# A change to a kernel

A Trainium2 kernel in raw Bass. Each change is traced through the code before it is run; then its result is given, and at the end why.

## The inputs

The reference program's inputs, by name, type and shape:

~~~text
L0_attn_a_x: float32 [2, 2048, 256]
L0_attn_a_ln_w: float32 [2, 256]
L0_attn_a_ln_b: float32 [2, 256]
L0_attn_a_in_proj_w: float32 [2, 1024, 256]
L0_attn_a_conv_w: float32 [2, 512, 4]
L0_attn_a_conv_b: float32 [2, 512]
L0_attn_a_x_proj_w: float32 [2, 48, 512]
L0_attn_a_dt_proj_w: float32 [2, 512, 16]
L0_attn_a_dt_proj_b: float32 [2, 512]
L0_attn_a_A_log: float32 [2, 512, 16]
L0_attn_a_D_skip: float32 [2, 512]
L0_attn_a_out_proj_w: float32 [2, 256, 512]
L0_attn_a_norm_f_w: float32 [256]
L0_attn_a_norm_f_b: float32 [256]
L0_attn_b_W_qkv: float32 [256, 768]
L0_attn_b_b_qkv: float32 [768]
L0_attn_b_W_proj: float32 [256, 256]
L0_attn_b_b_proj: float32 [256]
L0_ffn_slot_init: float32 [64, 256]
L0_ffn_slot_scale: float32 [64, 1]
L0_ffn_w1: float32 [128, 512]
L0_ffn_b1: float32 [128]
L0_ffn_w2: float32 [64, 128]
L0_ffn_b2: float32 [64]
L0_ffn_gru_wih: float32 [768, 256]
L0_ffn_gru_whh: float32 [768, 256]
L0_ffn_gru_bih: float32 [768]
L0_ffn_gru_bhh: float32 [768]
L0_ffn_wv: float32 [256, 256]
L0_ffn_bv: float32 [256]
L0_ffn_wo: float32 [256, 256]
L0_ffn_bo: float32 [256]
L0_ffn_tau: float32 [1]
~~~

## The kernel

This version passes the check below. Parts that the changes do not touch are left out, as marked.

~~~python
from contextlib import ExitStack
import concourse.bass as bass
from concourse import mybir
F32 = mybir.dt.float32
BF16 = mybir.dt.bfloat16
ALU = mybir.AluOpType
ACT = mybir.ActivationFunctionType
AX = mybir.AxisListType.X
P = 128
D = 256
KT = D // P
TOK = 4096
# ... lines 13 to 15 left out
DI = 512
CT = DI // P
NS = 16
R = 16
DC = 4
T = 512
TB = T // P
CHUNKS = 4
BATCH = 2
HALF = 512
STEPS = BATCH * CHUNKS
ALL = LAYERS * STEPS
SG = 4
EW = P // SG
NG = NS // SG
QT = P // EW
EG = DI // EW
UNITS = NG * EG
QUADS = UNITS // QT
DEC = 4
RING = 12
LAG = 11
ON_POOL = (3, 7, 11)
PP = len(ON_POOL)
# ... lines 40 to 45 stand in the diff
K_CW = 0
K_CB = K_CW + CT * DC
K_DTB = K_CB + CT
K_LNW = K_DTB + CT
K_LNB = K_LNW + KT
K_ALL = K_LNB + KT
D_GATE = (62, 63, 4, 7)
D_RES = (13, 16)
D_STATS = (6, 6, 6, 10)
D_MEAN = 11
D_CONV = (27, 30, 37, 38)
D_DT = (43, 43)
D_B = 42
D_XT = (46, 47, 50, 54)
D_U = (46, 48, 51, 57)
A_Z = (5, 6, 9, 15)
A_SILU = 42
A_HALO = 42
# ... lines 64 to 80 left out
P_XT = (47, 48, 50, 53)
P_DTT = (47, 49, 51, 57)
# ... lines 83 to 99 left out
    def wait(self, n=None):
# ... lines 101 to 104 left out
def mamba(nc, x, r, weights, consts):
# ... lines 106 to 110 left out
    drow = nc.dram_tensor("dt_rows", [CT, QT, EW, T], F32, kind="Internal").ap()
    with ExitStack() as ctx:
# ... lines 113 to 118 left out
        WP = sb("w_xproj", [P, CT, XW])
        DTW = sb("w_dt", [XW, DI])
# ... lines 121 to 124 left out
        ident = sb("ident", [P, P])
        sely = sb("state_sum", [P, EW])
        dtr = sb("dt_rep", [P, EG, T])
        uT = sb("u_tok", [P, TB, DI])
        pr = sb("u_B", [P, 2, TB, EG, P])
        crep = sb("C_rep", [P, NG, T])
# ... lines 131 to 134 left out
        xc = sb("conv_out", [P, CT, T])
        hT = sb("h_feat", [P, KT, T])
        X = sb("x_tok", [P, TB, D])
        dbl = sb("dt_B_C", [XW, T])
        BT = sb("B_tok", [P, 2, TB, NS])
        carry = sb("h_carry", [P, UNITS])
        zero = sb("zero", [P, 1])
        rows = sb("residual", [P, TB, D])
        edge = sb("zeros", [P, CT, DC - 1])
        st = sb("ln_stats", [P, TB, 6])
        mv = sb("ln_meanvar", [P, TB, 2])
        ve = sb("ln_vareps", [P, TB])
        half = sb("minushalf", [P, TB])
        rs = sb("ln_rstd", [P, TB])
        nm = sb("ln_shift", [P, TB])
        x0 = pr[:, 1].rearrange("p a b c -> p (a b c)").rearrange("p (g i d) -> p g i d", g=STEPS, i=TB)
        st0 = h[:, 0, 0:6 * TB * STEPS].rearrange("p (g i c) -> p g i c", g=STEPS, i=TB)
        mv0 = h[:, 1, 0:2 * TB * STEPS].rearrange("p (g i c) -> p g i c", g=STEPS, i=TB)
        ve0 = h[:, 2, 0:TB * STEPS].rearrange("p (g i) -> p g i", g=STEPS)
        rs0 = h[:, 3, 0:TB * STEPS].rearrange("p (g i) -> p g i", g=STEPS)
        PS = ctx.enter_context(nc.psum_tensor("psum", [P, 8, HALF], F32))
        YB = 2
        PA_, PB_ = 6, 7
        dt = xs[:, :, DC - 1:]
# ... lines 159 to 165 stand in the diff
        dtr_ld = [sem(f"dt_rep_loaded{ct}") for ct in range(CT)]
        def at(eng, name, n):
            if n > 0:
# ... lines 169 to 174 stand in the diff
        steps = range(-1, ALL + 1)
        with nc.Block() as block:
            @block.sync
            def _(sp):
                sp.dma_start(x0[:, 0], xv[0]).then_inc(x0_ld[0], 16)
                sp.dma_start(ident[:], ident_in).then_inc(S["ident"], 16)
                sp.dma_start(K[:], small_in).then_inc(S["const"], 16)
                sp.dma_start(A[:], alog_in).then_inc(S["a_ld"], 16)
                sp.dma_start(WX[:], wx_in[0]).then_inc(S["w_x"], 16)
                sp.dma_start(x0[:, 1], xv[1]).then_inc(x0_ld[1], 16)
                sp.dma_start(TAPS[:], taps_in[0]).then_inc(S["w_taps"], 16)
                for g0 in range(2, STEPS):
                    sp.dma_start(x0[:, g0], xv[g0]).then_inc(x0_ld[g0], 16)
                sp.dma_start(WP[:], wp_in[0]).then_inc(S["w_p"], 16)
                sp.dma_start(DTW[:], dtw_in[0]).then_inc(S["w_dt"], 16)
                sp.dma_start(sely[:], sely_in).then_inc(S["sely"], 16)
# ... lines 191 to 196 left out
                def copies_of_C(p, ng):
                    at(sp, "hc", UNITS * (p - 1) + EG * (ng + 1))
                    for n in range(SG):
                        i = ng * SG + n
                        sp.dma_start(crep[EW * n:EW * (n + 1), ng], crow[i:i + 1].to_broadcast([EW, T])).then_inc(c_ld[ng], 16)
# ... lines 202 to 208 left out
                for s in steps:
                    p = s + 1
                    if 0 <= s < ALL:
                        at(sp, "hc", UNITS * s)
                        at(sp, "c_st", 16 * (s + 1))
                        for n in range(SG):
                            i = (NG - 1) * SG + n
                            sp.dma_start(crep[EW * n:EW * (n + 1), NG - 1], crow[i:i + 1].to_broadcast([EW, T]))\
                                .then_inc(c_ld[NG - 1], 16)
                    if s == STEPS - 1:
# ... lines 219 to 223 left out
                        sp.dma_start(WP[:], wp_in[1]).then_inc(S["w_p"], 16)
                        sp.dma_start(DTW[:], dtw_in[1]).then_inc(S["w_dt"], 16)
                    if s >= 1:
                        at(sp, "r_st", 16 * (s - 1))
                        sp.dma_start(rows[:], rv[(s - 1) % STEPS]).then_inc(S["r_ld"], 16)
                        at(sp, "res", 2 * s)
# ... lines 230 to 235 left out
                    if s == STEPS:
                        at(sp, "o_mm", 2 * STEPS)
                        sp.dma_start(WO[:], wo_in[1]).then_inc(S["w_o"], 16)
                    if p < ALL:
                        at(sp, "dbl", p + 1)
                        if s >= 0:
                            sp.wait_ge(c_ld[NG - 1], 16 * SG * (s + 1))
                        sp.dma_start(crow, dbl[R + NS:R + 2 * NS]).then_inc(S["c_st"], 16)
                        at(sp, "c_st", 16 * (p + 1))
                        for ng in range(NG - 2 if p else 1):
# ... lines 246 to 249 left out
                        if s >= 0:
                            sp.wait_ge(dtr_ld[CT - 1], 16 * SG * (s + 1))
# ... lines 252 to 254 left out
                        for ct in range(CT):
                            at(sp, "dt_st" if ct < 2 else "dt_st2", 16 * (p + 1))
                            at(sp, "decay", UNITS * s + UNITS - EG + QT * (ct + 1))
                            for n in range(SG):
                                sp.dma_start(dtr[EW * n:EW * (n + 1), QT * ct:QT * (ct + 1)],
# ... lines 260 to 264 left out
                            if ct == (0 if p else CT - 1):
                                copies_of_C(p, NG - 2)
                sp.wait_ge(S["r_st"], 16 * ALL)
            @block.vector
            def _(dve):
# ... lines 270 to 283 left out
                def raw_norm(g0):
                    dve.wait_ge(S["x0_rstd"], g0 + 1)
                    for i in range(TB):
                        dve.tensor_scalar(x0[:, g0, i], x0[:, g0, i], mv0[:, g0, i, 0:1], rs0[:, g0, i:i + 1], ALU.subtract,
                                          ALU.mult).then_inc(S["r0"], 1)
                def stats(p, i):
# ... lines 290 to 292 left out
                    elif i == 0:
# ... lines 294 to 296 left out
                def averages(p):
                    own = Chain(dve, S["stats"], p * 2 * TB, TB)
                    own.wait()
                    for i in range(TB):
                        own.add(dve.bn_aggr(mv[:, i], st[:, i]))
                def conv(p, ct):
                    at(dve, "conv_mm", CT * p + ct + 1)
                    if ct == 0:
                        at(dve, "skip_mm", CT * p)
                    dve.scalar_tensor_tensor(xc[:, ct], xs[:, ct, DC - 1:], kc(p, K_CW, ct * DC + DC - 1),
                                             PS[:, conv_bank(p, ct)], ALU.mult, ALU.add).then_inc(S["conv"], 1)
                def raw_dt(p, ct):
                    at(dve, "dt_mm", CT * p + ct + 1)
                    if ct == 0:
                        at(dve, "halo", p + 1)
                    dve.tensor_scalar(dt[:, ct], PS[:, PA_ + ct], kc(p, K_DTB, ct), None, ALU.add)\
# ... lines 313 to 332 stand in the diff
                    at(dve, "ysum", QUADS * s + QUADS - CT + ct + 1)
                    at(dve, "sz", s + 1)
                    if s + 1 < ALL:
                        at(dve, "dt_st", 16 * (s + 2))
                        at(dve, "dt_st2", 16 * (s + 2))
                    dve.tensor_tensor(g[:, ct], PS[:, YB + ct], sz[:, ct], ALU.mult).then_inc(S["gated"], 1)
                def residual(s, i):
                    if s < 0:
                        return
                    at(dve, "o_mm", 2 * s + i + 1)
                    at(dve, "r_ld", 16 * (s + 1))
                    b = last_bank(2 * i)
                    new = PS[:, b:b + 2, 0:D] if s == ALL - 1 else PS[:, PA_ + i].rearrange("p (i d) -> p i d", d=D)
                    dve.tensor_tensor(rows[:, 2 * i:2 * i + 2], new, rows[:, 2 * i:2 * i + 2], ALU.add).then_inc(S["res"], 1)
                def scan(s, k):
                    u = s * UNITS + k
                    at(dve, "decay", u + 1)
                    at(dve, "b", u + 1)
                    if k % QT == 0:
                        at(dve, "ysum", u // QT - RING // QT + 1)
                        if s % CHUNKS:
                            at(dve, "carry", u // QT - QUADS + 1)
                    first = carry[:, k:k + 1] if s % CHUNKS else zero[:]
                    dve.tensor_tensor_scan(h[:, slot(u)], dec[:, u % DEC], PS[:, u % 2], first, ALU.mult, ALU.add)\
                        .then_inc(S["scan"], 1)
                def last_outputs():
                    at(dve, "carry", ALL * QUADS)
                    dve.wait_ge(c_ld[NG - 1], 16 * SG * ALL)
                    for u in range(ALL * UNITS - LAST_V, ALL * UNITS):
                        dve.tensor_tensor(h[:, slot(u)], h[:, slot(u)], crep[:, NG - 1], ALU.mult).then_inc(S["hc_v"], 1)
# ... lines 363 to 365 left out
                for s in steps:
# ... lines 367 to 369 left out
                    for k in range(UNITS):
                        if 0 <= s < ALL:
                            scan(s, k)
# ... lines 373 to 382 left out
                                stats(p, n)
                        if k == D_MEAN:
                            averages(p)
                        if p == 0:
                            for n in range(len(D_RAW)):
                                if k == D_RAW[n]:
                                    raw_stats(n + 1)
                                    if n:
                                        raw_norm(n)
                            if k == D_RAW[-1]:
                                raw_norm(len(D_RAW))
                        for n in range(len(D_CONV)):
                            if k == D_CONV[n]:
                                conv(p, n)
                        for n in range(len(D_DT)):
                            if k == D_DT[n]:
# ... lines 399 to 409 stand in the diff
                act.wait_ge(S["const"], 16)
                act.wait_ge(S["a_ld"], 16)
                act.activation(A[:], A[:], ACT.Exp).then_inc(S["A_exp"], 1)
                act.wait_ge(S["A_exp"], 1)
                act.activation(A[:], A[:], ACT.Copy, scale=-1.0).then_inc(S["A"], 1)
                act.wait_ge(S["A"], 1)
                def normalise(p):
                    at(act, "nm", p + 1)
                    for i in range(TB):
                        act.activation(X[:, i], X[:, i] if p else x0[:, 0, i], ACT.Identity, bias=nm[:, i:i + 1], scale=rs[:, i:i + 1])\
                            .then_inc(S["xh"], 1)
                def features(p):
                    for kt in range(KT):
                        at(act, "tp", KT * p + kt + 1)
                        if kt == 0:
                            at(act, "z_mm", CT * p)
                        act.activation(hT[:, kt], PS[:, PA_ + kt], ACT.Identity, bias=kc(p, K_LNB, kt),
                                       scale=kc(p, K_LNW, kt)).then_inc(S["hT"], 1)
                def raw_x(p, ct):
                    at(act, "x_mm", CT * p + ct + 1)
                    if ct == 0:
                        at(act, "o_mm", 2 * (p - 1))
                        at(act, "uT", TB * p)
                        at(act, "dt_st", 16 * p)
                        at(act, "dt_st2", 16 * p)
                    act.activation(xs[:, ct, DC - 1:], PS[:, x_bank(p, ct)], ACT.Copy).then_inc(S["x_ev"], 1)
                def halo(p):
                    at(act, "conv", CT * (p + 1))
                    last = edge[:] if (p + 1) % CHUNKS == 0 else xs[:, :, T:]
# ... lines 439 to 446 stand in the diff
                        act.activation(sz[:], sz[:], ACT.Silu).then_inc(S["sz"], 1)
                def raw_z(s, ct):
                    at(act, "z_mm", CT * s + ct + 1)
                    at(act, "gated", CT * (s - 1) + ct + 1)
                    act.activation(sz[:, ct], PS[:, PA_ + ct % 2], ACT.Copy).then_inc(S["z_ev"], 1)
                def projected(p):
                    at(act, "xp_mm", p + 1)
                    at(act, "c_st", 16 * p)
                    at(act, "bt_mm", p)
                    act.activation(dbl[:], PS[0:XW, PA_], ACT.Copy).then_inc(S["dbl"], 1)
                def softplus(p):
                    at(act, "dt_raw", 2 * (p + 1))
                    act.activation(dt[:, 0:2], dt[:, 0:2], ACT.Softplus).then_inc(S["dt"], 1)
                    for ct in range(2, CT):
                        at(act, "dt_mm", CT * p + ct + 1)
                        act.activation(dt[:, ct], PS[:, PA_ + ct % 2], ACT.Softplus, bias=kc(p, K_DTB, ct))\
                            .then_inc(S["dt"], 1)
                def decay(s, k):
                    u = s * UNITS + k
                    if k < EG and k % QT == 0:
                        act.wait_ge(dtr_ld[k // QT], 16 * SG * (s + 1))
                    at(act, "scan", u - DEC + 1)
                    act.activation(dec[:, u % DEC], dtr[:, k % EG], ACT.Exp,
                                   scale=A[:, s // STEPS, k:k + 1]).then_inc(S["decay"], 1)
                def keep(q):
                    if not 0 <= q < ALL * QUADS:
                        return
                    at(act, "scan", QT * (q + 1))
                    k = QT * (q % QUADS)
                    act.activation(carry[:, k:k + QT], h[:, slot(QT * q):slot(QT * q) + QT, T - 1], ACT.Copy)\
                        .then_inc(S["carry"], 1)
                def product(f, j):
                    tb, n = j // SG, j % SG
                    p, ng = f // NG, f % NG
                    if j in FIRST_A:
                        at(act, "uT", TB * p + tb + 1)
                    if j == 0:
                        if f == 1:
                            act.wait_ge(S["r0_st"], 16 * STEPS)
                        at(act, "bt", p + 1)
                        at(act, "b", EG * (f - 1))
                    act.activation(pr[:, f % 2, tb, :, EW * n:EW * (n + 1)],
                                   uT[:, tb].rearrange("p (g e) -> p g e", e=EW), ACT.Copy,
                                   scale=BT[:, p % 2, tb, SG * ng + n:SG * ng + n + 1]).then_inc(S["prod_a"], 1)
                for s in steps:
                    p = s + 1
                    for k in range(UNITS):
                        if k % QT == 0:
                            keep((s * UNITS + k - 2 * QT) // QT)
# ... lines 496 to 510 stand in the diff
                            normalise(p)
                        if k == A_FEAT:
                            features(p)
                        for n in range(len(A_X)):
                            if k == A_X[n]:
                                raw_x(p, n)
                        if k == A_PROJ:
                            projected(p)
                        if k == A_SP:
                            softplus(p)
            @block.gpsimd
            def _(pool):
                pool.memset(half[:], -0.5).then_inc(S["half"], 1)
                pool.wait_ge(S["half"], 1)
                def raw_rstd(g0):
# ... lines 526 to 528 left out
                def rstd(p):
# ... lines 530 to 535 left out
                    pool.tensor_tensor(nm[:], mv[:, :, 0], rs[:], ALU.mult).then_inc(S["rs"], 1)
                    at(pool, "rs", 3 * p + 3)
                    pool.tensor_scalar(nm[:], nm[:], -1.0, None, ALU.mult).then_inc(S["nm"], 1)
                def product(f, j):
                    tb, n = j // SG, j % SG
                    p, ng = f // NG, f % NG
# ... lines 542 to 544 left out
                    at(pool, "uT", TB * p + tb + 1)
                    at(pool, "bt", p + 1)
                    at(pool, "b", EG * (f - 1))
                    pool.tensor_tensor(pr[:, f % 2, tb, :, EW * n:EW * (n + 1)],
                                       uT[:, tb].rearrange("p (g e) -> p g e", e=EW),
                                       BT[:, p % 2, tb, SG * ng + n:SG * ng + n + 1].rearrange("p (g e) -> p g e", e=1)
                                       .to_broadcast([P, EG, EW]), ALU.mult).then_inc(S["prod_p"], 1)
                def output(s, k):
                    u = s * UNITS + k
                    if k % QT == 0:
                        at(pool, "carry", u // QT + 1)
                    if k % EG == 0:
                        pool.wait_ge(c_ld[k // EG], 16 * SG * (s + 1))
                    pool.tensor_tensor(h[:, slot(u)], h[:, slot(u)], crep[:, k // EG], ALU.mult).then_inc(S["hc"], 1)
                for s in steps:
                    p = s + 1
                    for k in range(UNITS):
                        if 0 <= s < ALL and s * UNITS + k < ALL * UNITS - LAST_V:
                            output(s, k)
                        f = s * NG + k // EG + 1
                        for n in range(PP):
                            if 0 <= f < ALL * NG and k % EG == G_PROD[n]:
                                product(f, ON_POOL[n])
# ... lines 568 to 575 left out
            def _(pe):
                pe.wait_ge(S["ident"], 16)
                def to_features(p):
                    at(pe, "xh", TB * (p + 1))
                    at(pe, "z_ev", CT * p)
                    at(pe, "res", 2 * (p - 1))
                    for kt in range(KT):
                        for i in range(TB):
                            ins = pe.transpose(PS[:, PA_ + kt, i * P:(i + 1) * P], X[:, i, kt * P:(kt + 1) * P], ident[:])
# ... lines 585 to 588 left out
                def project_x(p, ct, kt):
                    if kt == 0:
# ... lines 591 to 593 left out
                        at(pe, "conv", CT * p + ct - 1 if ct >= 2 and p else 0)
# ... lines 595 to 597 left out
                def conv(p, ct, j):
                    if j == 1:
                        if ct == 0:
                            at(pe, "w_taps", 16 * (p // STEPS + 1))
                            at(pe, "halo", p)
                            pe.wait_ge(S["zero"], 3)
                        at(pe, "x_ev", CT * p + ct + 1)
# ... lines 605 to 608 left out
                def project_z(s, ct, kt):
                    if not 0 <= s < ALL:
                        return
                    if kt == 0:
                        if ct == 0:
                            at(pe, "w_z", 16 * (s // STEPS + 1))
                            at(pe, "uT", TB * (s + 1))
                        else:
                            at(pe, "z_ev", CT * s + ct - 1)
                    ins = project(PA_ + ct % 2, WZ, ct, kt)
                    if kt == KT - 1:
                        ins.then_inc(S["z_mm"], 1)
                def skip(s, ct):
                    if not 0 <= s < ALL:
                        return
                    if ct == 0:
                        at(pe, "w_skip", 16 * (s // STEPS + 1))
                    at(pe, "gated", CT * (s - 1) + ct + 1)
                    pe.matmul(PS[:, YB + ct], SKIP[:, ct], xc[:, ct], start=True, stop=False).then_inc(S["skip_mm"], 1)
                def project_dt_B_C(p, ct):
                    if ct == 0:
                        at(pe, "w_p", 16 * (p // STEPS + 1))
                    at(pe, "silu", CT * p + ct + 1)
                    ins = pe.matmul(PS[0:XW, PA_], WP[:, ct], xc[:, ct], start=(ct == 0), stop=(ct == CT - 1))
                    if ct == CT - 1:
                        ins.then_inc(S["xp_mm"], 1)
                def tok_B(p):
                    at(pe, "dbl", p + 1)
                    for tb in range(TB):
                        ins = pe.transpose(PS[:, PB_, tb * XW:(tb + 1) * XW], dbl[:, tb * P:(tb + 1) * P], ident[0:XW, 0:XW])
                    ins.then_inc(S["bt_mm"], 1)
                def raw_dt(p, ct):
                    if ct == 0:
                        at(pe, "w_dt", 16 * (p // STEPS + 1))
                        at(pe, "dbl", p + 1)
                    elif ct == 1:
                        at(pe, "bt", p + 1)
                    else:
                        at(pe, "dt_raw", 2 * p + ct - 1)
# ... lines 648 to 673 stand in the diff
                        ins = pe.transpose(PS[:, u % 2, tb * P:(tb + 1) * P], pr[:, f % 2, tb, eg], ident[:])
                    ins.then_inc(S["b"], 1)
                def states(s, j):
                    if not 0 <= s < ALL:
                        return
                    q0 = s * UNITS + QT * j
                    if q0 == 0:
                        pe.wait_ge(S["sely"], 16)
                    at(pe, "hc", min(q0 + QT, ALL * UNITS - LAST_V))
                    if q0 + QT == ALL * UNITS:
                        pe.wait_ge(S["hc_v"], LAST_V)
                    for q in range(QT):
                        ins = pe.matmul(PS[EW * q:EW * (q + 1), YB + j % CT], sely[:], h[:, slot(q0 + q)],
                                        start=False, stop=(j >= QUADS - CT))
                    ins.then_inc(S["ysum"], 1)
                def project_out(s, i, part):
                    if not 0 <= s < ALL:
                        return
                    if part == 0:
                        if i == 0:
                            at(pe, "w_o", 16 * (s // STEPS + 1))
                            at(pe, "gated", CT * (s + 1))
# ... lines 696 to 698 left out
                    for ct in range(2 * part, 2 * part + 2):
                        ins = pe.matmul(PS[:, PA_ + i // 2, i % 2 * D:(i % 2 + 1) * D], g[:, ct, i * P:(i + 1) * P],
                                        WO[:, ct], start=(ct == 0), stop=(ct == CT - 1))
                    if i % 2 and part:
                        ins.then_inc(S["o_mm"], 1)
                def last_out(ct):
                    at(pe, "gated", CT * (ALL - 1) + ct + 1)
                    if ct == 0:
                        at(pe, "z_ev", CT * ALL)
                        at(pe, "res", 2 * (ALL - 1))
                        at(pe, "scan", UNITS * ALL)
                    for i in range(TB):
                        ins = pe.matmul(PS[:, last_bank(i), 0:D], g[:, ct, i * P:(i + 1) * P], WO[:, ct], start=(ct == 0),
                                        stop=(ct == CT - 1))
                        if ct == CT - 1 and i % 2:
                            ins.then_inc(S["o_mm"], 1)
                def warm(n):
                    for _ in range(n):
                        pe.transpose(PS[:, YB, 0:P], ident[:], ident[:])
# ... lines 718 to 726 left out
                for s in steps:
# ... lines 728 to 731 left out
                    for k in range(UNITS):
# ... lines 733 to 746 left out
                        if p >= ALL:
                            continue
                        if k == P_FEAT:
                            to_features(p)
                        for n in range(CT * KT):
                            if k == P_X[n]:
                                project_x(p, n // KT, n % KT)
                        for n in range(CT * (DC - 1)):
                            if k == P_CONV[n]:
                                conv(p, n // (DC - 1), n % (DC - 1) + 1)
                        for n in range(CT):
                            if k == P_PROJ[n]:
                                project_dt_B_C(p, n)
                        if k == P_B:
                            tok_B(p)
# ... lines 762 to 772 stand in the diff
HD = 128
TOPK = 8
F_W1 = 0
F_W2 = F_W1 + 2 * KT * HD
F_B1 = F_W2 + SL
F_SI = F_B1 + 1
F_SC = F_SI + D
F_TAU = F_SC + 1
F_B2 = F_TAU + 1
F_ALL = F_B2 + SL
U_IH = 0
U_HH = U_IH + KT * 3 * D
U_WV = U_HH + KT * 3 * D
U_WO = U_WV + KT * D
U_BV = U_WO + KT * D
U_ALL = U_BV + KT * P
# ... lines 789 to 792 left out
def slots(nc, tag, keep, gru_pack, rows, out=None, normed=None, loads=None):
# ... lines 794 to 811 left out
    with ExitStack() as ctx:
# ... lines 813 to 820 left out
        W, ident, S0, S0T, c1, rt, b2 = keep.W, keep.ident, keep.S0, keep.S0T, keep.c1, keep.rt, keep.b2
# ... lines 822 to 851 left out
        PS = ctx.enter_context(nc.psum_tensor(tag + "psum", [P, 8, HALF], F32))
        names = ("ident w_ld u_ld n_ld half const ones slots s_tp s_feat mean c_mm c1 rt b2 stats ve rs nm rn comb x_b x_v xa xn xn_p tp "
                 "xnT h_mm hT l_mm lg top shift rest ex mask es alpha a_tp aT slot_mm ws gi a_ld a_st a_ve a_rs a_xn g_tp giT pre_mm pre wvo_mm wvo "
                 "rz_mm n_mm rz_s n1 n2 n_t S1 s1_tp S1T so_mm SVo o_mm y stored").split()
        signals = Signals(nc)
        S = {n: signals.add(tag + n) for n in names}
        x_ld = [signals.add(f"{tag}x_loaded{g}") for g in range(G + 1)]
        r_ld = [signals.add(f"{tag}r_loaded{g}") for g in range(G + 1 if normed else 0)]
        with nc.Block() as block:
            @block.sync
            def _(sp):
                if normed:
# ... lines 864 to 870 left out
                    sp.dma_start(ident[:], ident_in).then_inc(S["ident"], 16)
# ... lines 872 to 891 left out
            def _(pool):
# ... lines 893 to 896 left out
                def rstd(n):
# ... lines 898 to 900 left out
                    pool.tensor_tensor(nm[:, n], gm[:, n], rs[:, n], ALU.mult).then_inc(S["nm"], 1)
# ... lines 902 to 908 left out
                def late_rstd():
# ... lines 910 to 913 left out
                    pool.tensor_tensor(keep.nm[:, t], keep.gm[:, t], keep.rs[:, t], ALU.mult).then_inc(S["nm"], 1)
                def attention_rows():
# ... lines 916 to 918 left out
                    for i in range(CH):
                        pool.tensor_scalar(keep.xn[:, i], xa[:, i], keep.mv[:, i, 0:1], keep.rs[:, i:i + 1], ALU.subtract, ALU.mult)\
                            .then_inc(S["a_xn"], 1)
                def norm_x(g):
# ... lines 923 to 925 left out
                    elif g == G - 1:
                        pool.wait_ge(S["nm"], 1)
                    for i in range(HG_, TG):
                        pool.tensor_scalar(xn[:, TG * g + i, 0:D], xa[:, TG * g + i], rs[:, n, i:i + 1], nm[:, n, i:i + 1],
                                           ALU.mult, ALU.add).then_inc(S["xn_p"], 1)
# ... lines 931 to 945 left out
            def _(dve):
                dve.memset(eps[:], EPS).then_inc(S["const"], 1)
                dve.memset(minus[:], -1.0).then_inc(S["const"], 1)
                def moments(n, src, g, loaded):
# ... lines 950 to 960 left out
                    dve.tensor_tensor(gm[:, n], mv[:, n, :, 0], minus[:], ALU.mult)
# ... lines 962 to 972 left out
                def combine(g):
                    if normed and g < G:
# ... lines 975 to 978 left out
                        dve.tensor_tensor(rr[:, t], rr[:, t], wb[:, 0:1].to_broadcast([P, TG, D]), ALU.mult)\
# ... lines 980 to 988 left out
                def top_k(g):
                    dve.wait_ge(S["l_mm"], g + 1)
                    dve.scalar_tensor_tensor(lg[:, g], PS[:, 6].rearrange("p (i s) -> p i s", s=SL), rt[:, 3:4],
                                             b2[:].rearrange("p (i s) -> p i s", i=1).to_broadcast([P, TG, SL]),
                                             ALU.mult, ALU.add).then_inc(S["lg"], 1)
# ... lines 994 to 1004 left out
                def weigh(g):
                    dve.wait_ge(S["rest"], TG * (g + 1))
                    dve.wait_ge(S["ex"], 2 * g + 1)
                    dve.scalar_tensor_tensor(al[:, g], lg[:, g], NEG, al[:, g], ALU.is_equal, ALU.mult).then_inc(S["mask"], 1)
# ... lines 1009 to 1014 left out
                    dve.tensor_tensor(al[:, g], al[:, g],
                                      es[:, g, 1].rearrange("p (i o) -> p i o", o=1).to_broadcast([P, TG, SL]),
                                      ALU.mult).then_inc(S["alpha"], 1)
                def late_moments():
# ... lines 1019 to 1024 left out
                    dve.tensor_scalar(keep.gm[:, t], keep.mv[:, t, 0], -1.0, None, ALU.mult)
                    dve.tensor_scalar(keep.ve[:, t], keep.mv[:, t, 1], EPS, None, ALU.add).then_inc(S["ve"], 1)
                dve.wait_ge(S["const"], 2)
                if normed:
# ... lines 1029 to 1031 left out
                    dve.tensor_scalar(S0[:], W[:, F_SI:F_SI + D], W[:, F_SC:F_SC + 1], None, ALU.mult).then_inc(S["slots"], 1)
                    dve.tensor_scalar(rt[:, 0:1], W[:, F_TAU:F_TAU + 1], -1.0, None, ALU.mult).then_inc(S["rt"], 1)
# ... lines 1034 to 1041 left out
                    dve.tensor_scalar(b2[:], W[:, F_B2:F_B2 + SL], rt[:, 3:4], None, ALU.mult).then_inc(S["b2"], 1)
# ... lines 1043 to 1045 left out
                    dve.tensor_scalar(mean[:], mean[:], 1.0 / SL, None, ALU.mult).then_inc(S["mean"], 1)
# ... lines 1047 to 1067 left out
                dve.tensor_scalar(gi[:], PS[:, 7, 0:D], ws[:, 1:2], None, ALU.mult).then_inc(S["gi"], 1)
                dve.wait_ge(S["rz_s"], 1)
                dve.wait_ge(S["pre"], 1)
                dve.tensor_tensor(hn[:, 1], hb[:, 0], rz[:, 0:D], ALU.mult).then_inc(S["n1"], 1)
# ... lines 1072 to 1077 left out
                dve.tensor_tensor(hn[:, 0], hn[:, 0], rz[:, D:], ALU.mult).then_inc(S["S1"], 1)
# ... lines 1079 to 1083 left out
                for m in range(NT // HG_):
                    four = xa[:, HG_ * m:HG_ * (m + 1)].rearrange("p (j i) d -> p i j d", i=2)
                    for i in range(2):
                        dve.wait_ge(S["o_mm"], 2 * m + i + 1)
# ... lines 1088 to 1100 left out
            def _(act):
# ... lines 1102 to 1118 left out
                def features(g):
                    if g < G:
                        for hf in range(2):
# ... lines 1122 to 1124 left out
                            for kt in range(KT):
                                act.activation(xnT[:, g % 2, kt, hf * HALF:(hf + 1) * HALF], PS[:, 2 * hf + kt], ACT.Copy)\
# ... lines 1127 to 1140 left out
                if normed:
                    norm_r(0)
                    act.wait_ge(S["s_tp"], 1)
                    act.activation(S0T[:].rearrange("p k s -> p (k s)"), PS[:, 4, 0:KT * P], ACT.Copy).then_inc(S["s_feat"], 1)
# ... lines 1145 to 1148 left out
                for g in range(G):
# ... lines 1150 to 1156 left out
                    if g == PREP:
                        act.wait_ge(S["pre_mm"], 1)
                        act.activation(hb[:].rearrange("p a d -> p (a d)"), PS[:, 7], ACT.Copy).then_inc(S["pre"], 1)
                    if g == PREP + 1:
                        act.wait_ge(S["wvo_mm"], 1)
                        act.activation(wvo[:].rearrange("p k d -> p (k d)"), PS[:, 7], ACT.Copy).then_inc(S["wvo"], 1)
                exponents(G - 1)
                for n in range(G):
                    g = ORDER[n]
                    act.wait_ge(S["a_tp"], n + 1)
                    act.activation(aT[:, HG_ * g:HG_ * (g + 1)].rearrange("p i t -> p (i t)"), PS[:, 4 + n % 2], ACT.Copy)\
                        .then_inc(S["aT"], 1)
                act.wait_ge(S["g_tp"], 1)
                act.activation(giT[:].rearrange("p k s -> p (k s)"), PS[:, 3, 0:KT * P], ACT.Copy).then_inc(S["giT"], 1)
# ... lines 1171 to 1175 left out
                for b in range(BATCH):
                    act.activation(S1T[:, b].rearrange("p k (i s) -> p k i s", s=SL),
                                   PS[:, 4, 0:KT * P].rearrange("p (k o s) -> p k o s", o=BATCH, s=SL)[:, :, b:b + 1]
                                   .to_broadcast([P, KT, 2, SL]), ACT.Copy).then_inc(S["S1T"], 1)
            @block.tensor
            def _(pe):
                def features(g):
                    if g >= G:
                        return
                    for hf in range(2):
# ... lines 1186 to 1191 left out
                        for i in range(HG_):
                            for kt in range(KT):
                                ins = pe.transpose(PS[:, 2 * hf + kt, i * P:(i + 1) * P],
                                                   xn[:, TG * g + HG_ * hf + i, kt * P:(kt + 1) * P], ident[:])
# ... lines 1196 to 1218 left out
                def gather(n):
                    for j in range(BATCH):
# ... lines 1221 to 1224 left out
                        for i in range(HG_):
                            ins = pe.transpose(PS[:, 4 + j, i * P:(i + 1) * P],
                                               al[:, g, 2 * i:2 * i + 2].rearrange("p i s -> p (i s)"), ident[:])
# ... lines 1228 to 1234 left out
                def warm(n):
                    for _ in range(n):
                        pe.transpose(PS[:, 1, 0:P], ident[:], ident[:])
# ... lines 1238 to 1268 left out
                if normed:
                    pe.wait_ge(S["ident"], 16)
                    pe.wait_ge(S["w_ld"], 16)
                    pe.wait_ge(S["slots"], 1)
                    for kt in range(KT):
                        ins = pe.transpose(PS[:, 4, kt * P:(kt + 1) * P], S0[:, kt * P:(kt + 1) * P], ident[:])
# ... lines 1275 to 1303 left out
                for kt in range(KT):
                    ins = pe.transpose(PS[:, 3, kt * P:(kt + 1) * P], gi[:, kt * P:(kt + 1) * P], ident[:])
# ... lines 1306 to 1318 left out
                for kt in range(KT):
                    ins = pe.transpose(PS[:, 4, kt * P:(kt + 1) * P], S1[:, kt * P:(kt + 1) * P], ident[:])
# ... lines 1321 to 1331 left out
                for m in range(NT // HG_):
# ... lines 1333 to 1336 left out
                    for j in range(2):
                        for i in range(2):
# ... lines 1339 to 1341 left out
                            if j:
                                ins.then_inc(S["o_mm"], 1)
# ... lines 1344 to 1359 left out
class Kept:
    def __init__(self, nc, ctx):
# ... lines 1362 to 1366 left out
        self.ident = sb("ident", [P, P])
# ... lines 1368 to 1386 left out
def attention(nc, keep):
# ... lines 1388 to 1399 left out
    with ExitStack() as ctx:
# ... lines 1401 to 1406 left out
        W, ident, identb, mask, xa, xn, V0, V1 = (keep.AW, keep.ident, keep.identb, keep.mask, keep.x, keep.xn, keep.V0,
# ... lines 1408 to 1413 left out
        pr = sb("probs", [P, 4, 4, P])
# ... lines 1415 to 1418 left out
        PS = ctx.enter_context(nc.psum_tensor("a_psum", [P, 8, HALF], F32))
        names = ("half init zero qS ve rs xn xb dve tp xnT q_mm q k_mm k kh v_mm v v0 s_mm max shift exp p_tp pT av rc y "
                 "y_tp yT o_mm o o_st o_mv o_ve o_rs o_nm").split()
        signals = Signals(nc)
        S = {n: signals.add("a_" + n) for n in names}
# ... lines 1424 to 1440 left out
        with nc.Block() as block:
# ... lines 1442 to 1456 left out
            def _(pool):
# ... lines 1458 to 1463 left out
                def normalise(s):
# ... lines 1465 to 1470 left out
                    for i in range(TG):
                        pool.tensor_scalar(xn[:, i], xa[:, TG * s + i], mv[:, i, 0:1], rs[:, i:i + 1], ALU.subtract, ALU.mult)\
# ... lines 1473 to 1480 left out
                def out_rstd(c):
# ... lines 1482 to 1485 left out
                    pool.tensor_tensor(keep.nm[:, t], keep.gm[:, t], keep.rs[:, t], ALU.mult).then_inc(S["o_nm"], 1)
# ... lines 1487 to 1521 left out
            def _(dve):
# ... lines 1523 to 1535 left out
                def out_variance(c):
# ... lines 1537 to 1541 left out
                    dve.tensor_scalar(keep.gm[:, t], keep.mv[:, t, 0], -1.0, None, ALU.mult)
# ... lines 1543 to 1552 left out
                def finish(J):
# ... lines 1554 to 1559 left out
                    dve.tensor_tensor(y[:, J % 2].rearrange("p (h d) -> p h d", h=NH), o3[:, :, 0:HW],
                                      rc[:, J % 2].rearrange("p (h o) -> p h o", o=1).to_broadcast([P, NH, HW]),
                                      ALU.mult).then_inc(S["y"], 1)
                def add(J):
                    dve.wait_ge(S["o_mm"], J + 1)
# ... lines 1565 to 1570 left out
                for n in range(LAST + 1):
                    if n < NU:
# ... lines 1573 to 1578 left out
                        dve.tensor_tensor(pr[:, n % 4], PS[:, n % 2].rearrange("p (h t) -> p h t", h=4),
# ... lines 1580 to 1594 left out
                    elif s:
# ... lines 1596 to 1600 left out
            def _(act):
                def evacuate(s, m):
                    if m < 2:
# ... lines 1604 to 1606 left out
                        act.activation(xnT[:, m], bank(s, m), ACT.Copy).then_inc(S["xnT"], 1)
                    elif m < 4:
# ... lines 1609 to 1627 left out
                for n in range(LAST + 1):
                    if n % 2 == 0 and 2 <= n < NU + 2:
                        for m in range(n - 2, n):
# ... lines 1631 to 1633 left out
                            act.activation(pT[:, m % 3].rearrange("p h t -> p (h t)"), PS[:, 2 + m % 2], ACT.Copy)\
                                .then_inc(S["pT"], 1)
                    if n < NU:
                        act.wait_ge(S["shift"], n + 1)
                        act.activation(pr[:, n % 4], pr[:, n % 4], ACT.Exp, scale=SCALE).then_inc(S["exp"], 1)
                    if tile_at(n, YT) is not None:
                        J = tile_at(n, YT)
                        act.wait_ge(S["y_tp"], J + 1)
                        if J >= 2:
                            act.wait_ge(S["o_mm"], J - 1)
                        act.activation(yT[:, J % 2].rearrange("p k t -> p (k t)"), PS[:, 6, 0:D], ACT.Copy)\
# ... lines 1645 to 1649 left out
            def _(pe):
                def free(s, m):
# ... lines 1652 to 1654 left out
                    elif s == 1 and m == 0:
                        pe.wait_ge(S["v"], 2)
                    elif m == 0:
                        if s:
                            pe.wait_ge(S["v"], 2 * s)
                    elif m <= 2:
                        pe.wait_ge(S["xnT"], KT * s + m)
                    elif m <= 4:
                        pe.wait_ge(S["q"], KT * s + m - 2)
                    elif m <= 6:
# ... lines 1665 to 1667 left out
                def prepare(s, m):
                    free(s, m)
                    if m < 2:
                        for i in range(TG):
                            if m == 0 and s:
                                pe.wait_ge(S["xn"], (s - 1) * TG + i + 1)
                            ins = pe.transpose(bank(s, m)[:, i * P:(i + 1) * P], xn[:, i, m * P:(m + 1) * P], ident[:])
                        ins.then_inc(S["tp"], 1)
                    elif m < 6:
# ... lines 1677 to 1714 left out
                def transp(n):
# ... lines 1716 to 1718 left out
                    for i in range(4):
                        ins = pe.transpose(PS[:, 2 + n % 2, i * P:(i + 1) * P], pr[:, n % 4, i], ident[:])
# ... lines 1721 to 1737 left out
                def y_transp(J):
# ... lines 1739 to 1741 left out
                    for kt in range(KT):
                        ins = pe.transpose(PS[:, 6, kt * P:(kt + 1) * P], y[:, J % 2, kt * P:(kt + 1) * P], ident[:])
                    ins.then_inc(S["y_tp"], 1)
                def project(J):
# ... lines 1746 to 1749 left out
                    ins.then_inc(S["o_mm"], 1)
# ... lines 1751 to 1769 left out
def hybrid(nc, x, norm_w, w_x, w_z, w_out, w_xproj, w_dt, skip, taps, small, a_log, ident, state_sum, slot_first, slot_gru, slot_rows,
           attn_pack, attn_mask, ident_bf16, out):
    r = nc.dram_tensor("mamba_residual", [TOK, D], F32, kind="Internal").ap()
    mamba(nc, x, r, (w_x, w_z, w_out, w_xproj, w_dt, skip, taps, small, a_log), (ident, state_sum))
    with ExitStack() as ctx:
        keep = Kept(nc, ctx)
        slots(nc, "f1_", keep, slot_gru, slot_rows, normed=(x, r, norm_w), loads=(slot_first, ident, attn_pack, ident_bf16, attn_mask))
        attention(nc, keep)
        slots(nc, "f2_", keep, slot_gru, slot_rows, out=out)
def mamba_layout(np, a):
# ... lines 1780 to 1782 left out
    for l in range(LAYERS):
# ... lines 1784 to 1787 left out
        wp.append(np.pad(f("x_proj_w")[l].T.reshape(CT, P, R + 2 * NS).transpose(1, 0, 2),
                         ((0, 0), (0, 0), (0, XW - R - 2 * NS))))
# ... lines 1790 to 1798 left out
        alog.append(f("A_log")[l].reshape(EG, EW, NG, SG).transpose(3, 1, 2, 0).reshape(P, UNITS))
    dt_w = np.zeros((LAYERS, XW, DI), f("dt_proj_w").dtype)
    dt_w[:, :R] = f("dt_proj_w").transpose(0, 2, 1)
    state_sum = (np.arange(P)[:, None] % EW == np.arange(EW)[None]).astype(np.float32)
# ... lines 1803 to 1828 left out
def kernel(**inputs):
# ... lines 1830 to 1839 left out
    ident = np.eye(P, dtype=np.float32)
    norm_w = np.stack([np.broadcast_to(np.asarray(inputs["L0_attn_a_norm_f_" + n]), (P, D)) for n in "wb"], 1)
    given = dict(x=x.reshape(TOK, D), norm_w=norm_w, **mamba_weights, ident=ident, state_sum=state_sum, slot_first=slot_first,
                 slot_gru=slot_gru, slot_rows=slot_rows, attn_pack=attn_pack, attn_mask=attn_mask.astype(bf16), ident_bf16=ident.astype(bf16))
# ... lines 1844 to 1852 left out
~~~

## The check

Each version is built for the chip and then run in the instruction-level simulator with its race detector on. The run must end, and the outputs must be finite and agree with the reference within bounds. A version can fail by a data race, a semaphore race, a deadlock, NaN or inf, wrong values, a read of memory that it has not written, or a refusal by the build. The simulator fills memory that was never written with NaN and refuses most reads of bytes that still belong to an earlier tile.

## Change 1, to the kernel above

~~~diff
--- before.py
+++ after.py
@@ -40,6 +40,8 @@
 PA = NG * TB - PP
 FIRST_A = [min(j for j in range(SG * tb, SG * tb + SG) if j not in ON_POOL) for tb in range(TB)]
 LAST_V = 3
+ON_DVE = (2, 6, 10, 14)
+PV = len(ON_DVE)
 AFTER_P = [sum(j < SG * (tb + 1) for j in ON_POOL) for tb in range(TB)]
 AFTER_A = [SG * (tb + 1) - n for tb, n in enumerate(AFTER_P)]
 XW = 64
@@ -159,7 +161,7 @@
         g = dt
         names = ("x0_stats x0_var x0_rstd r0 r0_st const ident a_ld sely zero x_ld r_ld r_st c_st dt_st dt_st2 w_x w_z w_o w_p w_dt w_skip w_taps A_exp A half stats rs nm xh tp hT x_mm "
                  "x_ev conv_mm conv halo xp_mm dbl silu z_mm z_ev sz dt_mm dt_raw dt bt_mm bt xcT_mm xcT dtT_mm uT skip_mm decay "
-                 "b scan carry hc hc_v ysum prod_a prod_p gated o_mm res").split()
+                 "b scan carry hc hc_v ysum prod_a prod_p prod_v gated o_mm res").split()
         S = {n: sem(n) for n in names}
         c_ld = [sem(f"C_loaded{n}") for n in range(NG)]
         x0_ld = [sem(f"x0_loaded{g}") for g in range(STEPS)]
@@ -169,6 +171,8 @@
                 eng.wait_ge(S[name], n)
         x_bank = lambda p, ct: PA_ + ct % 2 if p else ct
         conv_bank = lambda p, ct: PA_ + ct % 2 if p else CT + ct
+        xt_bank = lambda p, tb: PB_ if p else YB + tb
+        dtt_bank = lambda p, tb: PA_ if p else (0, 1, PA_, PB_)[tb]
         kc = lambda p, base, i, n=1: K[:, p // STEPS, base + i:base + i + n]
         last_bank = lambda i: PA_ + i if i < 2 else i - 2
         slot = lambda u: u % RING
@@ -313,20 +317,26 @@
                         .then_inc(S["dt_raw"], 1)
                 def tok_B(p):
                     at(dve, "bt_mm", p + 1)
-                    at(dve, "prod_a", PA * NG * (p - 1))
+                    at(dve, "prod_a", PA * NG * (p - 1) - PV)
                     at(dve, "prod_p", PP * NG * (p - 1))
                     dve.tensor_copy(BT[:, p % 2], PS[:, PB_, 0:TB * XW].rearrange("p (i c) -> p i c", i=TB)[:, :, R:R + NS])\
                         .then_inc(S["bt"], 1)
                 def tok_x(p, tb):
                     at(dve, "xcT_mm", TB * p + tb + 1)
                     if p:
-                        at(dve, "prod_a", PA * (NG * p - 1) + AFTER_A[tb])
+                        at(dve, "prod_a", PA * (NG * p - 1) + AFTER_A[tb] - PV)
                         at(dve, "prod_p", PP * (NG * p - 1) + AFTER_P[tb])
-                    dve.tensor_copy(uT[:, tb], PS[:, PB_]).then_inc(S["xcT"], 1)
+                    dve.tensor_copy(uT[:, tb], PS[:, xt_bank(p, tb)]).then_inc(S["xcT"], 1)
                 def tok_u(p, tb):
                     at(dve, "dtT_mm", TB * p + tb + 1)
                     dve.wait_ge(S["xcT"], TB * p + tb + 1)
-                    dve.tensor_tensor(uT[:, tb], PS[:, PA_], uT[:, tb], ALU.mult).then_inc(S["uT"], 1)
+                    dve.tensor_tensor(uT[:, tb], PS[:, dtt_bank(p, tb)], uT[:, tb], ALU.mult).then_inc(S["uT"], 1)
+                def first_product(j):
+                    tb, n = j // SG, j % SG
+                    at(dve, "uT", tb + 1)
+                    at(dve, "bt", 1)
+                    dve.tensor_scalar(pr[:, 0, tb, :, EW * n:EW * (n + 1)], uT[:, tb].rearrange("p (g e) -> p g e", e=EW),
+                                      BT[:, 0, tb, n:n + 1], None, ALU.mult).then_inc(S["prod_v"], 1)
                 def gate(s, ct):
                     if not 0 <= s < ALL:
                         return
@@ -399,11 +409,18 @@
                                 raw_dt(p, n)
                         if k == D_B:
                             tok_B(p)
+                        if p == 0 and k == D_XT[0]:
+                            for n in range(TB):
+                                tok_x(p, n)
+                            for n in range(TB):
+                                tok_u(p, n)
+                            for j in ON_DVE:
+                                first_product(j)
                         for n in range(len(D_XT)):
-                            if k == D_XT[n]:
+                            if p and k == D_XT[n]:
                                 tok_x(p, n)
                         for n in range(len(D_U)):
-                            if k == D_U[n]:
+                            if p and k == D_U[n]:
                                 tok_u(p, n)
             @block.scalar
             def _(act):
@@ -439,8 +456,8 @@
                     act.activation(xs[:, :, 0:DC - 1], last, ACT.Copy).then_inc(S["halo"], 1)
                 def silus(s):
                     if s + 1 < ALL:
-                        at(act, "conv", CT * (s + 2))
                         for ct in range(CT):
+                            at(act, "conv", CT * (s + 1) + ct + 1)
                             act.activation(xc[:, ct], xc[:, ct], ACT.Silu, bias=kc(s + 1, K_CB, ct)).then_inc(S["silu"], 1)
                     if s >= 0:
                         at(act, "z_ev", CT * (s + 1))
@@ -496,15 +513,17 @@
                         if 0 <= s < ALL:
                             decay(s, k)
                         f, j = s * NG + k // EG + 1, k % EG
-                        if 0 <= f < ALL * NG and j not in ON_POOL:
+                        if 0 <= f < ALL * NG and j not in ON_POOL and (f or j not in ON_DVE):
                             product(f, j)
                         for n in range(len(A_Z)):
                             if 0 <= s < ALL and k == A_Z[n]:
                                 raw_z(s, n)
-                        if k == A_HALO and p < ALL:
+                        if k == A_HALO and 0 < p < ALL:
                             halo(p)
                         if s < ALL and k == A_SILU:
                             silus(s)
+                        if k == A_HALO and p == 0:
+                            halo(0)
                         if p >= ALL:
                             continue
                         if k == A_NORM:
@@ -648,26 +667,32 @@
                     pe.matmul(PS[:, PA_ + ct % 2], DTW[:, ct * P:(ct + 1) * P], dbl[:], start=True, stop=True)\
                         .then_inc(S["dt_mm"], 1)
                 def tok_x(p, tb):
-                    if tb == 0:
+                    if p == 0:
+                        at(pe, "silu", CT)
+                        at(pe, "conv", CT)
+                        at(pe, "x_ev", CT)
+                    elif tb == 0:
                         at(pe, "dt", 3 * (p + 1))
                     else:
                         at(pe, "xcT", TB * p + tb)
                     for ct in range(CT):
-                        ins = pe.transpose(PS[:, PB_, ct * P:(ct + 1) * P], xc[:, ct, tb * P:(tb + 1) * P], ident[:])
+                        ins = pe.transpose(PS[:, xt_bank(p, tb), ct * P:(ct + 1) * P], xc[:, ct, tb * P:(tb + 1) * P], ident[:])
                     ins.then_inc(S["xcT_mm"], 1)
                 def tok_dt(p, tb):
                     if tb == 0:
                         at(pe, "dt", 3 * (p + 1))
-                    else:
+                    elif p:
                         at(pe, "uT", TB * p + tb)
                     for ct in range(CT):
-                        ins = pe.transpose(PS[:, PA_, ct * P:(ct + 1) * P], dt[:, ct, tb * P:(tb + 1) * P], ident[:])
+                        ins = pe.transpose(PS[:, dtt_bank(p, tb), ct * P:(ct + 1) * P], dt[:, ct, tb * P:(tb + 1) * P], ident[:])
                     ins.then_inc(S["dtT_mm"], 1)
                 def inject(s, k):
                     u = s * UNITS + k
                     f, eg = s * NG + k // EG, k % EG
                     if eg == 0:
-                        at(pe, "prod_a", PA * (f + 1))
+                        at(pe, "prod_a", PA * (f + 1) - PV)
+                        if f == 0:
+                            at(pe, "prod_v", PV)
                         at(pe, "prod_p", PP * (f + 1))
                     at(pe, "scan", u - 1)
                     for tb in range(TB):
@@ -762,11 +787,16 @@
                         for n in range(len(P_DT)):
                             if k == P_DT[n]:
                                 raw_dt(p, n)
+                        if p == 0 and k == P_XT[0]:
+                            for n in range(TB):
+                                tok_x(p, n)
+                            for n in range(TB):
+                                tok_dt(p, n)
                         for n in range(len(P_XT)):
-                            if k == P_XT[n]:
+                            if p and k == P_XT[n]:
                                 tok_x(p, n)
                         for n in range(len(P_DTT)):
-                            if k == P_DTT[n]:
+                            if p and k == P_DTT[n]:
                                 tok_dt(p, n)
         signals.clear()
 SL = 64
~~~

### Trace

1. Hunks in order.
- Constants: `ON_DVE = (2, 6, 10, 14)`, `PV = 4`.
- A semaphore `prod_v`.
- `xt_bank` (p=0: banks 2..5, else 7) and `dtt_bank` (p=0: banks 0, 1, 6, 7, else 6).
- Vector: `prod_a` thresholds lose `PV`; `tok_x`/`tok_u` use the new banks; `first_product` writes `pr[:, 0]`.
- Vector schedule: at p=0, k=46, four `tok_x`, four `tok_u`, four products.
- Scalar: `silus` waits on `conv` per ct; product f=0 skips `ON_DVE`; `halo(0)` moves after `silus(-1)`.
- Tensor: `tok_x(0)` waits on `silu`, `conv`, `x_ev`; `tok_dt(0)` drops the `uT` wait; `inject` gets `prod_a - PV` and `prod_v`; at k=47 all `tok_x(0)`, then all `tok_dt(0)`.

2. `prod_a` counts. PA = 4*4-3 = 13. For f=0 ScalarE now does 0,1,4,5,8,9,12,13,15, nine products, so 13-4 = 9. After f the total is 13(f+1)-4.
- `inject` f=0 waits for 9, f=1 for 22, f=31 for 412: all exact.
- `tok_B`: p=1 gives -4, and `at` skips it (BT[:, 1] is then unused); p=2 gives 52-4 = 48, exactly f=0..3.
- `tok_x`: p=1 gives 39+AFTER_A-4 = 35+AFTER_A, with f=0..2 totalling 35.

AFTER_A applies to f=3, where all 13 remain on ScalarE. The counts agree.

3. Do the skipped products carry a wait that later ones need? `FIRST_A` is the lowest j per tb not on Pool: 0, 4, 8, 12. None is in `ON_DVE`, and j=0 still waits for `bt`. `ON_POOL` (3, 7, 11) is disjoint from `ON_DVE`, so f=0 has 9+3+4 = 16 writers of 16 slices.

4. `first_product` operands. j=2,6,10,14 give tb=0..3, n=2. The output `pr[:, 0, tb, :, 64:96]` is [P, 16, 32]; the input `uT[:, tb]` rearranged is [P, 16, 32]; the scalar is `BT[:, 0, tb, 2:3]`, one value per partition. For f=0, ng=0, so column n is the same as `SG * ng + n`. The Trainium skill's Vector page allows a [P, 1] scalar operand. It also warns that its drain does not make a same-engine read-after-write safe; `at(dve, "uT", tb + 1)` and `at(dve, "bt", 1)` supply the waits. `x0` aliases only `pr[:, 1]`, so half 0 is free.

5. Readers and later writers of these bytes. `inject(0,0)` waits for `prod_v` 4 before transposing. The next writers of `pr[:, 0]` are f=2 products, waiting for `b` >= 16, which follows `inject`. `uT` is rewritten at p=1 after f=3 `prod_a` counts, themselves behind f=2's wait on `b`, hence behind `prod_v`. `BT[:, 0]` is rewritten at p=2 after 48. Closed.

6. Banks 2..5 in `tok_x(0)`. Earlier users: `x_bank(0, ct)` banks 0..3, read by ScalarE; `conv_bank(0, ct)` banks 4..7, read by VectorE. `at(pe, "x_ev", CT)` and `at(pe, "conv", CT)` cover both. The source `xc` is final after `silu` 4. The old wait on `dt` protected bank 7, which is not used here. VectorE reads bank 2+tb after `xcT_mm` tb+1, while PE writes another bank.

7. Banks 0, 1, 6, 7 in `tok_dt(0)`. Banks 0 and 1 were evacuated by `x_ev` 4. Bank 7 held `tok_B`, whose copy raises `bt`, awaited by `raw_dt` ct=1. Banks 6 and 7 held `raw_dt`; the last evacuations are inside `softplus`, whose 1+2 increments make `dt` 3, awaited at tb=0. Four distinct banks make the dropped `uT` wait unnecessary between tb values.

8. What overwrites banks 0, 1, 6, 7 next, with `uT` no longer awaited in `tok_dt(0)`? `inject(0,0)` writes bank 0 after `prod_a` 9, whose j=12 waits for `uT` 4, so all `tok_u(0)` reads are over. `project_z(0,0)` writes bank 6 after `at(pe, "uT", TB * (s + 1))` = 4, and its ct=1 on bank 7 follows on PE. `to_features(1)` waits for `z_ev` 4, behind those. Closed.

9. What overwrites banks 2..5 next? `skip(0, ct)` writes bank 2+ct, and its only bank wait, `gated` 4*(-1)+ct+1, is not positive, so none is issued. Protection must come from PE program order: an earlier `inject(0,0)` (`prod_v` 4 implies `uT` 4, thus all `tok_x` copies) or `project_z(0,0)` (`uT` 4). The calls to `skip`, `inject` and `project_z` lie in the left-out lines 733 to 746. `skip` returns for s<0, so it cannot run in the step of `tok_x(0)`. If it came first in step 0, PE could write bank 2+ct while VectorE reads. `scan(0,0)` at k=0 needs `inject(0,0)`, which gives no order against `skip` by itself. This remains open as an unseen line.

10. `warm` transposes into bank 2 as well. Its calls are left out. A call between `tok_x(0, 0)` and the copy would damage the data; nothing printed shows such a call.

11. Accumulation bits in banks 2..5: the transposes set bits, but `skip` uses `start=True` over all 128 partitions and 512 columns, clearing and overwriting before `states` adds with `start=False`. The PSUM page supports that.

12. Scalar reorder. For p=0, `silus(-1)` waits for `conv` 1, 2, 3, 4 in turn, and VectorE issues conv in ct order at k=27, 30, 37, 38. Silu touches only `xc[:, ct]`. Then `halo(0)` waits for `conv` 4. For p>=1 halo is still first and the smaller waits are already met. VectorE `raw_dt(0,0)` waits for `halo` 1; silu does not wait for `raw_dt`, so no cycle. At s=-1 the z part of `silus` is skipped by `if s >= 0`.

13. Deadlock at k=46/47. VectorE waits for `xcT_mm` 1..4 and `dtT_mm` 1..4. PE needs `silu`, `conv`, `x_ev`, then `dt` 3. ScalarE's `softplus` needs `dt_raw` 2 (VectorE k=43, earlier) and `dt_mm` 4. The prior code also waited for `dt` 3 on PE at k=47 before moving on, so `raw_dt` already precedes it. ScalarE reaches f=0 products at k=48, and these need `uT`. `A_SP` is left out, but the old `tok_x(0,0)` likewise needed `dt` before `uT`. VectorE never waits for a product in this block. No cycle.

14. Reuse of sources: `raw_x(1,0)` overwrites `xs` (the `dt` alias) after `uT` 4, hence after all `dtT_mm`. `conv(1,0)` overwrites `xc` after `skip_mm` 4, which is later in PE order than `tok_x(0)`, and MATMULs complete in program order by the Trainium skill's TensorE page. At p=1, `tok_x` and `tok_dt` return to banks 7 and 6 behind `dt` 6.

15. Weighing: counts, banks and operands agree, and no printed line shows a fault. The riskiest access is the new use of banks 2..5 before `skip(0)`; `prod_v`/`prod_a` in `inject(0,0)` or `uT` in `project_z(0,0)` closes it if either precedes `skip`, which is likely because the first scan needs `inject` at k=0. A PSUM race there is the main alternative. The forecast is a pass.

Verdict before the run: it passes the check (chance of passing: 77 in 100).

### Result

The version failed with a data race.

~~~text
PsumBankConflict: PSUM bank conflict (core 0): DVE READ(psum) and the earlier PE WRITE(psum) both use PSUM bank 6, partitions 0-31, and nothing orders them: the earlier instruction is PE instruction #29 and engine DVE is only synchronized with PE instructions through #25.
Prior Instruction I-13085 :  PE Matmult wait:S[m_silu]>=1 out=[dt.float32@psum_set+3072:[[4096, 64], [1, 512]]] in=[dt.float32@conv_out_set:[[2048, 128], [1, 512]], dt.float32@w_xproj_set:[[256, 128], [1, 64]]] start_tensor_calc=True stop_tensor_calc=False tile_size=(128, 64) tile_position=(0, 0) 
Current Instruction I-1223 : DVE TensorScalarPtr wait:S[m_conv_mm]>=3 out=[dt.float32@conv_out_set+1024:[[2048, 128], [1, 512]]] in=[dt.float32@x_dt_gated_set+1033:[[2060, 128], [1, 512]], dt.float32@small_set+11:[[56, 128], [1, 1]], dt.float32@psum_set+3072:[[4096, 128], [1, 512]]] op0=AluOpType.mult reverse0=False op1=AluOpType.add reverse1=False apply_transpose=False is_tensor_scalar_addr=False is_scalar_tensor_tensor=True is_tensor_tensor_scan=False negate_second_output=False  update:S[m_conv]++1
~~~

## Trying a fix

The message pairs PE's write of `PS[0:XW, PA_]`, bank 6, in `project_dt_B_C(0, 0)`, issued after `silu` 1, with VectorE's `conv(0, 2)`, which waits for `conv_mm` 3 and reads `conv_bank(0, 2)` = CT + 2 = 6. PE's write is #29; VectorE is synchronized only through #25. Before the change, `silus(-1)` waited for `conv` 4, so even `silu` 1 meant that all four convolution banks had been read. The per-ct wait makes `silu` 1 follow only `conv` 1, from bank 4. A repair can put the bank 6 read before PE's first projection. Waiting for `conv` on PE at ct 0 does that and keeps the early silus. For p >= 1 `halo(p)` still gives that order; bank 7's `tok_B` follows `silu` 4, and `tok_x(0)` has its own `conv` wait.

~~~diff
--- before.py
+++ after.py
@@ -648,4 +648,5 @@
                     if ct == 0:
                         at(pe, "w_p", 16 * (p // STEPS + 1))
+                        at(pe, "conv", CT * (p + 1))
                     at(pe, "silu", CT * p + ct + 1)
                     ins = pe.matmul(PS[0:XW, PA_], WP[:, ct], xc[:, ct], start=(ct == 0), stop=(ct == CT - 1))
~~~

The new wait orders all four VectorE convolution reads before PE writes bank 6. It should not deadlock: the old `silu` 1 already required `conv` 4 at this same place, and for later p it still does through `halo`. No count or space changes. The remaining risk is a conflict hidden so far, chiefly banks 2 to 5 against `skip` or a `warm` call in a left-out line. A pass is likely. Chance of passing: 85 in 100.

The patched version passed the check.

The pass confirms that PE's projection lacked an order behind the convolution reads; the patched version was not run on a chip. The patch cures the fault. It gives up overlap of the first projections with the later convolution reads at p=0, and `CT * (p + 1)` counts one read more than bank 6 needs: `CT * p + CT - 1` would do there, untested. "The per-ct wait makes `silu` 1 follow only `conv` 1" holds only together with the move of `halo(0)`.

## Why change 1 failed

A PE write and a VectorE read of one bank × quadrant need an order, whatever the addresses; the Trainium skill's PSUM page and the check say so. Before the change two waits for `conv` 4 stood ahead of `silu` 1: the one in `silus(-1)` and the one in `halo(0)`. A chip could be harmed too: the matmul can overwrite conv output before it is read, or collide with the read. No chip run is shown.

The trace in hindsight. Step 12 stopped short. It noted that silu waits "in turn" and that "Silu touches only `xc[:, ct]`", then checked the scalar reorder for cycles alone. It did not list who waits on `silu`, and `project_dt_B_C` does, from the first value on. Step 6 had listed convolution banks 4..7, but checked only the new users of 2..5.

Step 7 named `tok_B` and `raw_dt` in banks 6 and 7, omitting the projection in bank 6. Step 15 ranked banks 2..5 as the riskiest and found no fault in any printed line, though the printed lines held one.

The question in step 9 about `skip` was no fault in the run: the patched version keeps the same `xt_bank` and `skip` lines and passes the check.

To carry over. When a wait for a whole group is split into one wait per part, or moved behind work that it stood ahead of, list every waiter on the semaphores raised by that work and check what each relied on the whole group to have finished reading or writing: here a PSUM bank, elsewhere any shared memory.
